# A change to a kernel

A Trainium2 kernel in Tile for eight cores. Each change is traced through the code before it is run; then its result is given, and at the end why.

## The inputs

From the reference program:

~~~python
kernel_name = 'mk_seq_preln_d1_jaxref_r8_a8c573'
_drawn_inputs = setup_float32
def setup_float32(seed: int=0):
    np.random.seed(seed)
    _w = jnp.asarray
    def _L0_attn_setup():
        import jax, jax.numpy as jnp
        import numpy as np
        B, T, E, H = (2, 256, 128, 16)
        D = E // H
        key = jax.random.key(0)
        k = jax.random.split(key, 6)
        return {'x': jax.random.normal(k[0], (B, T, E), dtype=jnp.float32), 'w_att_val': jax.random.normal(k[1], (H, D, D), dtype=jnp.float32) * (6.0 / D) ** 0.5, 'wv_w': jax.random.normal(k[2], (E, E), dtype=jnp.float32) * E ** (-0.5), 'wv_b': jnp.zeros((E,), dtype=jnp.float32), 'out_w': jax.random.normal(k[3], (E, E), dtype=jnp.float32) * E ** (-0.5), 'out_b': jnp.zeros((E,), dtype=jnp.float32)}
    _L0_attn_in = _L0_attn_setup()
    def _L0_ffn_setup():
        import jax, jax.numpy as jnp
        import numpy as np
        B, T, C, E, K, CAP, H = (8, 256, 128, 8, 2, 512, 512)
        key = jax.random.key(0)
        ks = jax.random.split(key, 6)
        s = 0.02
        return {'x': jax.random.normal(ks[0], (B, T, C), jnp.float32), 'rw1': s * jax.random.normal(ks[1], (C, H), jnp.float32), 'rb1': jnp.zeros((H,), jnp.float32), 'rw2': s * jax.random.normal(ks[2], (H, E), jnp.float32), 'rb2': jnp.zeros((E,), jnp.float32), 'ew1': s * jax.random.normal(ks[3], (E, C, H), jnp.float32), 'eb1': jnp.zeros((E, H), jnp.float32), 'ew2': s * jax.random.normal(ks[4], (E, H, C), jnp.float32), 'eb2': jnp.zeros((E, C), jnp.float32)}
    _L0_ffn_in = _L0_ffn_setup()
    _d = {'L0_attn_x': _L0_attn_in['x'], 'L0_attn_w_att_val': _L0_attn_in['w_att_val'], 'L0_attn_wv_w': _L0_attn_in['wv_w'], 'L0_attn_wv_b': _L0_attn_in['wv_b'], 'L0_attn_out_w': _L0_attn_in['out_w'], 'L0_attn_out_b': _L0_attn_in['out_b'], 'L0_ffn_rw1': _L0_ffn_in['rw1'], 'L0_ffn_rb1': _L0_ffn_in['rb1'], 'L0_ffn_rw2': _L0_ffn_in['rw2'], 'L0_ffn_rb2': _L0_ffn_in['rb2'], 'L0_ffn_ew1': _L0_ffn_in['ew1'], 'L0_ffn_eb1': _L0_ffn_in['eb1'], 'L0_ffn_ew2': _L0_ffn_in['ew2'], 'L0_ffn_eb2': _L0_ffn_in['eb2']}
    _x0 = _d['L0_attn_x']
    _d['L0_attn_x'] = jax.random.normal(jax.random.fold_in(jax.random.key(0), 1), (8, 512, 128), dtype=_x0.dtype)
    del _x0
    return _d
def setup_float32(seed=0):
    import zlib
    import numpy as np
    out = dict(_drawn_inputs(seed))
    spreads = {'L0_attn_wv_b': (0.0, 0.1),
     'L0_attn_out_b': (0.0, 0.1),
     'L0_ffn_rb1': (0.0, 0.1),
     'L0_ffn_rb2': (0.0, 0.1),
     'L0_ffn_eb1': (0.0, 0.757),
     'L0_ffn_eb2': (0.0, 0.1)}
    factors = {'L0_ffn_ew1': 2.693}
    for name, (base, spread) in spreads.items():
        noise = np.random.default_rng([zlib.crc32(name.encode()), seed]).standard_normal(out[name].shape)
        drawn = base * np.exp(spread * noise) if base else spread * noise
        out[name] = jnp.asarray(drawn.astype(out[name].dtype))
    for name, factor in factors.items():
        out[name] = (out[name] * factor).astype(out[name].dtype)
    return out
def setup_inputs():
    return {k: jnp.asarray(v).astype(jnp.bfloat16) for k, v in setup_float32(0).items()}
~~~

## The kernel

This version passes the check below.

~~~python
import numpy as np
import ml_dtypes
import concourse.bass as bass
import concourse.tile as tile
from concourse import mybir
from concourse.replica_groups import get_dma_mask_from_physical
from concourse.libnrt import CoreAddress, logical_to_physical_core_id
BF = mybir.dt.bfloat16
F32 = mybir.dt.float32
AF = mybir.ActivationFunctionType
OP = mybir.AluOpType
PSUM = bass.MemoryType.PSUM
def input_shard_spec():
    return {"L0_attn_x": (("core_a", "core_b", "hbm"), None, None)}
def kernel(tc, ins, outs):
    nc = tc.nc
    out = outs[0]
    x_d = ins["L0_attn_x"]
    NCH, NH, D, E, NE, HID = 4, 16, 8, 128, 8, 512
    cmat = np.zeros((128, 256), np.float32)
    cmat[:, 0:128] = np.eye(128)
    cmat[:, 128:256] = np.triu(np.ones((128, 128)), 1)
    cmat_d = nc.inline_tensor(cmat.astype(ml_dtypes.bfloat16), name="cmat")
    rk = np.zeros((8, 8, 128), np.float32)
    for p in range(8):
        rk[p, :p, :] = 1.0
    rk_d = nc.inline_tensor(rk, name="rankmask")
    RZ_MIN, RZ_MAX = 1e-30, 1e25
    ALL_OK = int(np.float32(2 * 128 * NCH * NH).view(np.int32))
    SCALE = 1.0 / float(np.sqrt(8.0))
    groups = [list(range(8))]
    with (
        tc.tile_pool(name="const", bufs=1) as cp,
        tc.tile_pool(name="pp", bufs=14) as pp,
        tc.tile_pool(name="hp", bufs=4) as hp,
        tc.tile_pool(name="wk", bufs=2) as wk,
        tc.tile_pool(name="sc", bufs=5, space=PSUM) as scp,
        tc.tile_pool(name="zp", bufs=1, space=PSUM) as zp,
        tc.tile_pool(name="mp", bufs=1, space=PSUM) as mp,
        tc.tile_pool(name="op", bufs=1, space=PSUM) as op_,
    ):
        xt = cp.tile([128, NCH, E], BF, name="xt")
        cm = cp.tile([128, 256], BF, name="cm")
        wbd = cp.tile([128, 4, 128], BF, name="wbd")
        wvn = cp.tile([128, 128], BF, name="wvn")
        won = cp.tile([128, 128], BF, name="won")
        wvb = cp.tile([128, 1], BF, name="wvb")
        outb = cp.tile([1, 128], BF, name="outb")
        rb2b = cp.tile([128, NE], BF, name="rb2b")
        wraw = cp.tile([128, 9, HID], BF, name="wraw")
        wlast = cp.tile([128, 9, HID], BF, name="wlast")
        w1 = cp.tile([128, 9, HID], BF, name="w1")
        w2 = cp.tile([128, NE, 4, E], BF, name="w2")
        rw2 = cp.tile([128, 4, NE], BF, name="rw2")
        b2b = cp.tile([128, NE, E], BF, name="b2b")
        rmask = cp.tile([8, 128], F32, name="rmask")
        ident, tri = cm[:, 0:128], cm[:, 128:256]
        rw1_d, ew1_d = ins["L0_ffn_rw1"], ins["L0_ffn_ew1"]
        xpad = cp.tile([128, NCH, NH, 32], BF, name="xpad")
        nc.gpsimd.memset(wbd[:].bitcast(mybir.dt.uint32), 0)
        nc.gpsimd.memset(xpad[:].bitcast(mybir.dt.uint32), 0)
        nc.gpsimd.memset(xpad[:, :, :, 8:9], 1.0)
        nc.sync.dma_start(out=xt[:], in_=x_d.rearrange("b (p c) e -> p (b c) e", c=NCH))
        nc.scalar.dma_start(out=cm[:], in_=cmat_d[:])
        nc.scalar.dma_start(out=wvn[:], in_=ins["L0_attn_wv_w"][:, :])
        watt = ins["L0_attn_w_att_val"].rearrange("(g j) d e -> j d g e", j=4)
        for j in range(4):
            nc.sync.dma_start(out=wbd[32 * j:32 * j + 8, :, 32 * j:32 * j + 8], in_=watt[j])
        nc.sync.dma_start(out=won[:], in_=ins["L0_attn_out_w"][:, :])
        nc.sync.dma_start(out=wvb[:], in_=ins["L0_attn_wv_b"].rearrange("(p o) -> p o", o=1))
        nc.sync.dma_start(out=outb[:], in_=ins["L0_attn_out_b"].rearrange("(o e) -> o e", o=1))
        nc.sync.dma_start(out=wraw[:, 0, :], in_=rw1_d[:, :])
        nc.sync.dma_start(out=wlast[:, 0, :], in_=rw1_d[127:128, :].broadcast_to([128, HID]))
        nc.sync.dma_start(out=wraw[:, 1:9, :], in_=ew1_d.rearrange("e c h -> c e h"))
        nc.sync.dma_start(
            out=wlast[:, 1:9, :],
            in_=ew1_d[:, 127:128, :].rearrange("e c h -> c e h").broadcast_to([128, NE, HID]),
        )
        nc.sync.dma_start(out=rw2[:], in_=ins["L0_ffn_rw2"].rearrange("(j p) e -> p j e", p=128))
        nc.sync.dma_start(
            out=rb2b[:], in_=ins["L0_ffn_rb2"].rearrange("(o e) -> o e", o=1).broadcast_to([128, NE]))
        nc.sync.dma_start(out=w2[:], in_=ins["L0_ffn_ew2"].rearrange("e (j p) c -> p e j c", p=128))
        nc.sync.dma_start(
            out=b2b[:],
            in_=ins["L0_ffn_eb2"].rearrange("(o e) c -> o e c", o=1).broadcast_to([128, NE, E]),
        )
        nc.sync.dma_start(out=w1[127:128, 0, :], in_=ins["L0_ffn_rb1"].rearrange("(o h) -> o h", o=1))
        nc.sync.dma_start(out=w1[127:128, 1:9, :], in_=ins["L0_ffn_eb1"].rearrange("(o e) h -> o e h", o=1))
        pid = nc.sync.partition_id()
        nc.sync.dma_start(out=rmask[:], in_=rk_d[bass.ds(pid, 1)].rearrange("o r m -> (o r) m"))
        cnt_sb = cp.tile([1, 8], F32, name="cnt_sb")
        cnt_all = cp.tile([8, 8], F32, name="cnt_all")
        mine = [cp.tile([128, E], BF, name=f"mine{c}") for c in range(NCH)]
        fin2 = [cp.tile([128, 8, 2, E], BF, name=f"fin{q}") for q in range(2)]
        fin = [fin2[c // 2][:, :, c % 2, :] for c in range(NCH)]
        dgs = [cp.tile([128, NE, 128], BF, name=f"dg{c}") for c in range(NCH)]
        ones_row = cp.tile([1, 128], BF, name="ones_row")
        ones_col = cp.tile([128, 1], BF, name="ones_col")
        eps = cp.tile([128, 1], F32, name="eps")
        vaug = cp.tile([128, NCH, NH, 9], BF, name="vaug")
        x2 = [cp.tile([128, 128], BF, name=f"x2_{i}") for i in range(2)]
        wz = cp.tile([128, 512], BF, name="wz")
        nc.vector.memset(wz[:], 0.0)
        nc.vector.memset(eps[:], 1e-5)
        mhalf = cp.tile([128, 1], F32, name="mhalf")
        nc.vector.memset(mhalf[:], -0.5)
        nc.vector.memset(ones_row[:], 1.0)
        nc.vector.memset(ones_col[:], 1.0)
        nc.gpsimd.memset(vaug[:, :, :, 8:9], 1.0)
        for i in range(2):
            nc.gpsimd.memset(x2[i][:, 127:128], 1.0)
        nc.scalar.preload_act_table_set("natural_log_exp_and_others")
        with tc.collective(replica_groups=groups, sems=5, shared_outs=[cnt_all[:]] + [f[:] for f in fin2]) as cc, tc.manual_schedule():
            s_cnt, *s_fin = cc.sems
            st = wk.tile([128, NCH, 6], F32, name="st")
            mv = wk.tile([128, NCH, 2], F32, name="mv")
            for c in range(NCH):
                nc.vector.bn_stats(out=st[:, c, :], in_=xt[:, c, :])
            for c in range(NCH):
                nc.vector.bn_aggr(out=mv[:, c, :], in_=st[:, c, :])
            lnv = wk.tile([128, NCH], F32, name="lnv")
            rstd = wk.tile([128, NCH], F32, name="rstd")
            nc.scalar.activation(lnv[:], mv[:, :, 1], AF.Ln, bias=eps[:])
            nc.scalar.activation(rstd[:], lnv[:], AF.Exp, scale=-0.5)
            xn = cp.tile([128, NCH, E], BF, name="xn")
            nmr = wk.tile([128, NCH], F32, name="nmr")
            nc.vector.scalar_tensor_tensor(
                out=nmr[:], in0=mv[:, :, 0], scalar=-1.0, in1=rstd[:], op0=OP.mult, op1=OP.mult)
            for c in range(3, NCH):
                nc.scalar.activation(
                    xpad[:, c, :, 0:8], xt[:, c, :].rearrange("p (h d) -> p h d", d=8), AF.Identity,
                    bias=nmr[:, c:c + 1], scale=rstd[:, c:c + 1])
            for c in range(3):
                nc.vector.tensor_scalar(
                    out=xpad[:, c, :, 0:8], in0=xt[:, c, :].rearrange("p (h d) -> p h d", d=8),
                    scalar1=mv[:, c, 0:1], scalar2=rstd[:, c:c + 1], op0=OP.subtract, op1=OP.mult,
                )
            def norm_x(c):
                nc.vector.tensor_scalar(
                    out=xn[:, c, :], in0=xt[:, c, :], scalar1=mv[:, c, 0:1], scalar2=rstd[:, c:c + 1],
                    op0=OP.subtract, op1=OP.mult,
                )
            xg = cp.tile([128, 4, 512], BF, name="xg")
            xw = cp.tile([128, 4, 512], BF, name="xw")
            wvo = cp.tile([128, 256], BF, name="wvo")
            wvT, woT = wvo[:, 0:128], wvo[:, 128:256]
            xT = cp.tile([128, 512], BF, name="xT")
            xres = cp.tile([128, NCH, E], F32, name="xres")
            cb = cp.tile([128, 128], F32, name="cb")
            x1 = cp.tile([128, NCH, E], F32, name="x1")
            x2T = cp.tile([128, NCH, 128], BF, name="x2T")
            yall = cp.tile([128, NCH, NE, E], BF, name="yall")
            mask = cp.tile([128, NCH, NE], BF, name="mask")
            gate = cp.tile([128, NCH, NE], F32, name="gate")
            lsa = cp.tile([128, NCH, NE], F32, name="lsa")
            mxa = cp.tile([128, NCH, NE], F32, name="mxa")
            ob = op_.tile([128, 512], F32, name="o")
            o_r = ob[:, 0:144].rearrange("p (h d) -> p h d", d=9)
            hop_a = ob[:, 144:208].bitcast(BF)
            hop_b = ob[:, 256:384]
            hop_c = ob[:, 384:392]
            def warm(n):
                t = mp.tile([128, 512], F32, name="m")
                for _ in range(n):
                    nc.tensor.matmul(t[:], lhsT=wz[:, 0:128], rhs=wz[:], start=True, stop=True)
            def pad(n):
                t = mp.tile([128, 92], F32, name="m")
                for _ in range(n):
                    nc.tensor.matmul(t[:], lhsT=wz[:, 0:128], rhs=wz[:, 0:92], start=True, stop=True)
            def group_t(g, t):
                for c in range(NCH):
                    nc.tensor.transpose(t[:, 128 * c:128 * c + 128], xpad[:, c, 4 * g:4 * g + 4, :], ident)
                nc.vector.tensor_copy(out=xg[:, g, :], in_=t)
            def xw_chunk(c, g0, g1, pool, name, act):
                t = pool.tile([128, 4, 128], F32, name=name)
                for g in range(g0, g1):
                    nc.tensor.matmul(
                        t[:, g, :], lhsT=wbd[:, g, :], rhs=xg[:, g, 128 * c:128 * c + 128], start=True, stop=True)
                gs, cs = slice(g0, g1), slice(128 * c, 128 * c + 128)
                if act:
                    nc.scalar.activation(xw[:, gs, cs], t[:, gs, :], AF.Copy)
                else:
                    nc.vector.tensor_copy(out=xw[:, gs, cs], in_=t[:, gs, :])
            pss, pts = {}, {}
            def burst(p):
                c, g = divmod(p, 4)
                for j in range(4):
                    pss[4 * p + j] = scp.tile([128, 4, 128], F32, name="s")
                for js in ((0, 0), (1, 0), (2, 0), (0, 1), (1, 1), (2, 1), (0, 2), (1, 2), (2, 2), (3, 0),
                           (0, 3), (1, 3), (2, 3), (3, 1), (3, 2), (3, 3)):
                    j, s = js
                    nc.tensor.matmul(
                        pss[4 * p + j][:, s, :],
                        lhsT=xg[32 * j:32 * j + 32, g, 128 * s:128 * s + 128],
                        rhs=xw[32 * j:32 * j + 32, g, 128 * c:128 * c + 128],
                        start=True, stop=True,
                    )
            def expo(m):
                pt = pts[m] = pp.tile([128, 4, 128], BF, name="p")
                nc.scalar.activation(pt[:], pss.pop(m)[:], AF.Exp, scale=SCALE)
            def pv(m):
                h = m % 16
                pt = pts.pop(m)
                for s in range(4):
                    nc.tensor.matmul(
                        o_r[:, h, :], lhsT=pt[:, s, :], rhs=vaug[:, s, h, :], start=(s == 0), stop=(s == 3))
            okt = cp.tile([128, 2, NCH, NH], BF, name="okt")
            flag = cp.tile([1, 1], F32, name="flag")
            lnt = {}
            def post(c):
                rz = wk.tile([128, NH, 1], F32, name="rz")
                nc.vector.reciprocal(out=rz[:], in_=o_r[:, :, 8:9])
                nc.gpsimd.tensor_scalar(out=okt[:, 0, c, :], in0=rz[:, :, 0], scalar1=RZ_MIN, scalar2=None, op0=OP.is_ge)
                nc.gpsimd.tensor_scalar(out=okt[:, 1, c, :], in0=rz[:, :, 0], scalar1=RZ_MAX, scalar2=None, op0=OP.is_le)
                on = wk.tile([128, NH, 8], BF, name="on")
                nc.vector.tensor_tensor(out=on[:], in0=o_r[:, :, 0:8], in1=rz[:].broadcast_to([128, NH, 8]), op=OP.mult)
                yield
                nc.tensor.transpose(hop_a, on[:].rearrange("p h d -> p (h d)"), ident)
                oT = wk.tile([128, 128], BF, name="oT")
                nc.vector.tensor_copy(out=oT[:], in_=hop_a)
                yield
                nc.tensor.matmul(hop_b, lhsT=oT[:], rhs=woT[:], start=True, stop=True)
                nc.vector.tensor_tensor(out=x1[:, c, :], in0=hop_b, in1=xres[:, c, :], op=OP.add)
                if c == 3:
                    yield
                st2 = wk.tile([128, 6], F32, name="st2")
                mv2 = lnt["mv2"] = wk.tile([128, 2], F32, name="mv2")
                nc.vector.bn_stats(out=st2[:], in_=x1[:, c, :])
                nc.vector.bn_aggr(out=mv2[:], in_=st2[:])
                (nc.gpsimd if c < 3 else nc.vector).tensor_scalar(
                    out=mv2[:, 1:2], in0=mv2[:, 1:2], scalar1=1e-5, scalar2=None, op0=OP.add)
                yield
                r2 = lnt["r2"] = wk.tile([128, 1], F32, name="r2")
                nc.gpsimd.tensor_tensor(out=r2[:], in0=mv2[:, 1:2], in1=mhalf[:], op=OP.pow)
                yield
                xx = x2[c % 2]
                nc.vector.tensor_scalar(
                    out=xx[:, 0:127], in0=x1[:, c, 0:127], scalar1=mv2[:, 0:1], scalar2=r2[:],
                    op0=OP.subtract, op1=OP.mult,
                )
                yield
                nc.tensor.transpose(hop_a, xx[:], ident)
                nc.vector.tensor_copy(out=x2T[:, c, :], in_=hop_a)
                yield
                hr = wk.tile([128, 4, 128], BF, name="hr")
                if c < 3:
                    z = zp.tile([128, 4, 128], F32, name="z")
                    for j in range(4):
                        nc.tensor.matmul(z[:, j, :], lhsT=w1[:, 0, 128 * j:128 * j + 128], rhs=x2T[:, c, :], start=True, stop=True)
                    nc.vector.tensor_scalar(out=hr[:], in0=z[:], scalar1=0.0, scalar2=None, op0=OP.max)
                else:
                    for q in range(2):
                        z = scp.tile([128, 2, 128], F32, name="s")
                        for j in range(2):
                            jj = 2 * q + j
                            nc.tensor.matmul(z[:, j, :], lhsT=w1[:, 0, 128 * jj:128 * jj + 128], rhs=x2T[:, c, :], start=True, stop=True)
                        if q == 0:
                            nc.vector.tensor_scalar(out=hr[:, 0:2, :], in0=z[:], scalar1=0.0, scalar2=None, op0=OP.max)
                        else:
                            nc.scalar.activation(hr[:, 2:4, :], z[:], AF.Relu)
                yield
                for j in range(4):
                    nc.tensor.matmul(hop_c, lhsT=hr[:, j, :], rhs=rw2[:, j, :], start=(j == 0), stop=(j == 3))
                ls = lsa[:, c, :]
                nc.vector.tensor_tensor(out=ls, in0=hop_c, in1=rb2b[:], op=OP.add)
                mx = mxa[:, c, :]
                nc.vector.max(out=mx, in_=ls)
                nc.vector.tensor_scalar(out=mask[:, c, :], in0=ls, scalar1=mx[:, 1:2], scalar2=None, op0=OP.is_ge)
            def gates():
                df = wk.tile([128, NCH, NE], F32, name="df")
                nc.gpsimd.tensor_tensor(
                    out=df[:], in0=lsa[:], in1=mxa[:, :, 0:1].broadcast_to([128, NCH, NE]), op=OP.subtract)
                ex = wk.tile([128, NCH, NE], F32, name="ex")
                nc.scalar.activation(ex[:], df[:], AF.Exp)
                eg = wk.tile([128, NCH, NE], F32, name="eg")
                nc.gpsimd.tensor_tensor(out=eg[:], in0=ex[:], in1=mask[:], op=OP.mult)
                sm = wk.tile([128, NCH, 1], F32, name="sm")
                nc.vector.reduce_sum(out=sm[:], in_=eg[:], axis=mybir.AxisListType.X)
                rs = wk.tile([128, NCH, 1], F32, name="rs")
                nc.vector.reciprocal(out=rs[:], in_=sm[:])
                nc.gpsimd.tensor_tensor(
                    out=gate[:], in0=eg[:], in1=rs[:].broadcast_to([128, NCH, NE]), op=OP.mult)
            def at(t, c):
                return t[:, bass.ds(c, 1), :].rearrange("p a b -> p (a b)")
            def safe_chunk(c, hidden):
                on = wk.tile([128, NH, 8], BF, name="on")
                mxp = wk.tile([128, 128], BF, name="mxp")
                nc.vector.memset(mxp[:], 0.0)
                cs = bass.ds(c * 128, 128)
                with tc.For_i(0, 4, 1) as g:
                    gx = wk.tile([128, 512], BF, name="gx")
                    gw = wk.tile([128, 128], BF, name="gw")
                    nc.vector.tensor_copy(out=gx[:], in_=at(xg, g))
                    nc.vector.tensor_copy(out=gw[:], in_=xw[:, bass.ds(g, 1), cs].rearrange("p a b -> p (a b)"))
                    for j in range(4):
                        js = slice(32 * j, 32 * j + 32)
                        t = scp.tile([128, 512], F32, name="s")
                        nc.tensor.matmul(t[:], lhsT=gw[js, :], rhs=gx[js, :], start=True, stop=True)
                        nc.vector.reduce_max(out=mxp[:, 32 * j + 8:32 * j + 9], in_=t[:], axis=mybir.AxisListType.X)
                    t = scp.tile([128, 128], BF, name="s")
                    nc.tensor.transpose(t[:], mxp[:], ident)
                    xs = wk.tile([128, 128], BF, name="xs")
                    nc.vector.tensor_tensor(out=xs[:], in0=gw[:], in1=t[:], op=OP.subtract)
                    po = scp.tile([128, 4, 9], F32, name="s")
                    for j in range(4):
                        js = slice(32 * j, 32 * j + 32)
                        t = scp.tile([128, 4, 128], F32, name="s")
                        for s in range(4):
                            nc.tensor.matmul(
                                t[:, s, :], lhsT=gx[js, 128 * s:128 * s + 128], rhs=xs[js, :],
                                start=True, stop=True)
                        pt = pp.tile([128, 4, 128], BF, name="p")
                        nc.scalar.activation(pt[:], t[:], AF.Exp, scale=SCALE)
                        for s in range(4):
                            nc.tensor.matmul(
                                po[:, j, :], lhsT=pt[:, s, :], rhs=at(vaug[:, s], 4 * g + j),
                                start=(s == 0), stop=(s == 3))
                    rz = wk.tile([128, 4, 1], F32, name="rz4")
                    nc.vector.reciprocal(out=rz[:], in_=po[:, :, 8:9])
                    nc.vector.tensor_tensor(
                        out=on[:, bass.ds(4 * g, 4), :], in0=po[:, :, 0:8], in1=rz[:].broadcast_to([128, 4, 8]), op=OP.mult)
                t = scp.tile([128, 128], BF, name="s")
                nc.tensor.transpose(t[:], on[:].rearrange("p h d -> p (h d)"), ident)
                oT = wk.tile([128, 128], BF, name="oT")
                nc.vector.tensor_copy(out=oT[:], in_=t[:])
                t = scp.tile([128, 128], F32, name="s")
                nc.tensor.matmul(t[:], lhsT=oT[:], rhs=woT[:], start=True, stop=True)
                xc = wk.tile([128, 128], F32, name="xc")
                nc.vector.tensor_tensor(out=xc[:], in0=t[:], in1=at(xres, c), op=OP.add)
                nc.vector.tensor_copy(out=at(x1, c), in_=xc[:])
                st2 = wk.tile([128, 6], F32, name="st2")
                mv2 = lnt["mv2"]
                nc.vector.bn_stats(out=st2[:], in_=xc[:])
                nc.vector.bn_aggr(out=mv2[:], in_=st2[:])
                nc.vector.tensor_scalar(out=mv2[:, 1:2], in0=mv2[:, 1:2], scalar1=1e-5, scalar2=None, op0=OP.add)
                r2 = lnt["r2"]
                nc.gpsimd.tensor_tensor(out=r2[:], in0=mv2[:, 1:2], in1=mhalf[:], op=OP.pow)
                nc.vector.tensor_scalar(
                    out=x2[0][:, 0:127], in0=xc[:, 0:127], scalar1=mv2[:, 0:1], scalar2=r2[:],
                    op0=OP.subtract, op1=OP.mult,
                )
                t = scp.tile([128, 128], BF, name="s")
                nc.tensor.transpose(t[:], x2[0][:], ident)
                xcT = wk.tile([128, 128], BF, name="xcT")
                nc.vector.tensor_copy(out=xcT[:], in_=t[:])
                nc.vector.tensor_copy(out=at(x2T, c), in_=xcT[:])
                hh = hp.tile([128, 4, 128], BF, name="h")
                hidden(hh, w1[:, 0, :], xcT[:])
                t = scp.tile([128, NE], F32, name="s")
                for j in range(4):
                    nc.tensor.matmul(t[:], lhsT=hh[:, j, :], rhs=rw2[:, j, :], start=(j == 0), stop=(j == 3))
                ls = wk.tile([128, NE], F32, name="ls")
                mx = wk.tile([128, NE], F32, name="mx")
                nc.vector.tensor_tensor(out=ls[:], in0=t[:], in1=rb2b[:], op=OP.add)
                nc.vector.max(out=mx[:], in_=ls[:])
                nc.vector.tensor_copy(out=at(lsa, c), in_=ls[:])
                nc.vector.tensor_copy(out=at(mxa, c), in_=mx[:])
                nc.vector.tensor_scalar(out=at(mask, c), in0=ls[:], scalar1=mx[:, 1:2], scalar2=None, op0=OP.is_ge)
                with tc.For_i(0, NE, 1) as e:
                    hh = hp.tile([128, 4, 128], BF, name="h")
                    hidden(hh, at(w1, e + 1), xcT[:])
                    t = scp.tile([128, E], F32, name="s")
                    for j in range(4):
                        nc.tensor.matmul(
                            t[:], lhsT=hh[:, j, :], rhs=at(w2[:, :, j], e), start=(j == 0), stop=(j == 3))
                    nc.vector.tensor_tensor(
                        out=at(yall[:].rearrange("p c e f -> p (c e) f"), c * 8 + e), in0=t[:], in1=at(b2b, e), op=OP.add)
            def safe(n1, n2):
                def hidden(hh, w, xT_):
                    z = scp.tile([128, 4, 128], F32, name="s")
                    for j in range(4):
                        nc.tensor.matmul(z[:, j, :], lhsT=w[:, 128 * j:128 * j + 128], rhs=xT_, start=True, stop=True)
                    nc.vector.tensor_scalar(out=hh[:], in0=z[:], scalar1=0.0, scalar2=None, op0=OP.max)
                with tc.For_i(0, NCH, 1) as c:
                    safe_chunk(c, hidden)
                begun = [(c, e, y) for c, e3, y in yq for e in range(e3 - 3, e3 + 1)]
                begun += [(i // 8, i % 8, ys[i // 8]) for i in range(n2 // 4 * 4, n2)]
                begun += [(i // 8, i % 8, None) for i in range(n2, n1)]
                for c, e, y in begun:
                    hh = hp.tile([128, 4, 128], BF, name="h") if y else hhs[8 * c + e]
                    hidden(hh, w1[:, 1 + e, :], x2T[:, c, :])
                    if y:
                        for j in range(4):
                            nc.tensor.matmul(y[:, e % 4, :], lhsT=hh[:, j, :], rhs=w2[:, e, j, :], start=(j == 0), stop=(j == 3))
            hhs, ys = {}, {}
            zs = {}
            yq = []
            def l1(i, pool, name, nw=0):
                c, e = divmod(i, 8)
                z = zs[i] = pool.tile([128, 4, 128], F32, name=name)
                for _ in range(nw):
                    nc.tensor.matmul(z[:, 0:3, :], lhsT=wz[:, 0:128], rhs=wz[:, 0:384], start=True, stop=True)
                for j in range(4):
                    nc.tensor.matmul(z[:, j, :], lhsT=w1[:, 1 + e, 128 * j:128 * j + 128], rhs=x2T[:, c, :], start=True, stop=True)
            def relu(i, act):
                hh = hhs[i] = hp.tile([128, 4, 128], BF, name="h")
                if act:
                    nc.scalar.activation(hh[:], zs.pop(i)[:], AF.Relu)
                else:
                    nc.vector.tensor_scalar(out=hh[:], in0=zs.pop(i)[:], scalar1=0.0, scalar2=None, op0=OP.max)
            def l2(i, pool, name):
                c, e = divmod(i, 8)
                if e % 4 == 0:
                    ys[c] = pool.tile([128, 4, E], F32, name=name)
                hh = hhs.pop(i)
                for j in range(4):
                    nc.tensor.matmul(ys[c][:, e % 4, :], lhsT=hh[:, j, :], rhs=w2[:, e, j, :], start=(j == 0), stop=(j == 3))
                if e % 4 == 3:
                    yq.append((c, e, ys[c]))
            def yevac():
                while yq:
                    c, e, y = yq.pop(0)
                    nc.vector.tensor_tensor(out=yall[:, c, e - 3:e + 1, :], in0=y[:], in1=b2b[:, e - 3:e + 1, :], op=OP.add)
            pad(46)
            group_t(0, scp.tile([128, 512], BF, name="s")[:])
            norm_x(0)
            xw_chunk(0, 0, 1, scp, "s", True)
            group_t(1, mp.tile([128, 512], BF, name="m")[:])
            burst(0)
            expo(0)
            xw_chunk(0, 1, 2, mp, "m", False)
            expo(1)
            tw = zp.tile([128, 512], F32, name="z")
            def warm_z(n):
                for _ in range(n):
                    nc.tensor.matmul(tw[:], lhsT=wz[:, 0:128], rhs=wz[:], start=True, stop=True)
            warm_z(1)
            group_t(2, mp.tile([128, 512], BF, name="m")[:])
            group_t(3, ob[:, 128:384].bitcast(BF))
            warm_z(1)
            norm_x(1)
            norm_x(2)
            norm_x(3)
            burst(1)
            xw_chunk(0, 2, 4, mp, "m", False)
            t = zp.tile([128, 512], BF, name="z")
            for c in range(NCH):
                nc.tensor.transpose(t[:, 128 * c:128 * c + 128], xn[:, c, :], ident)
            nc.vector.tensor_copy(out=xT[:], in_=t[:])
            expo(2)
            expo(3)
            expo(4)
            expo(5)
            warm(2)
            burst(2)
            tw = zp.tile([128, 512], F32, name="z")
            warm_z(1)
            twv = ob[:, 0:128].bitcast(BF)
            nc.tensor.transpose(twv[:, 0:128], wvn[:], ident)
            nc.tensor.transpose(twv[:, 128:256], won[:], ident)
            nc.vector.tensor_copy(out=wvo[:], in_=twv)
            warm_z(1)
            t = mp.tile([128, NCH, NH, 8], F32, name="m")
            for c in range(NCH):
                nc.tensor.matmul(t[:, c, :, :], lhsT=xT[:, 128 * c:128 * c + 128], rhs=wvT[:], start=True, stop=True)
            nc.vector.tensor_copy(out=vaug[:, :, :, 0:8], in_=t[:])
            warm_z(1)
            def fold(i, eng):
                eng.tensor_tensor(
                    out=w1[0:127, i, :], in0=wraw[0:127, i, :], in1=wlast[0:127, i, :], op=OP.subtract)
            fold(0, nc.gpsimd)
            def setup_res():
                t = mp.tile([128, 128], F32, name="m")
                nc.tensor.matmul(t[:], lhsT=wvb[:].broadcast_to([128, 128]), rhs=woT[:], start=True, stop=False)
                nc.tensor.matmul(t[:], lhsT=ones_row[:], rhs=outb[:], start=False, stop=True)
                nc.vector.tensor_copy(out=cb[:], in_=t[:])
                for c in range(NCH):
                    nc.gpsimd.tensor_tensor(out=xres[:, c, :], in0=xt[:, c, :], in1=cb[:], op=OP.add)
                for i in (2, 4):
                    fold(i, nc.gpsimd)
            WARM = {13: 2, 14: 1, 15: 1, 17: 1, 19: 1, 20: 1, 22: 1, 23: 1, 24: 1, 26: 1, 28: 1, 30: 1}
            HOPS = (2, 4, 5, 7, 10, 11, 13)
            gens = {}
            n1 = n2 = 0
            due = {}
            def hops(m, only):
                for c in list(gens):
                    d = m - 16 * (c + 1)
                    if d in HOPS and not only:
                        next(gens[c], None)
            for m in range(5, 64):
                j, p = m % 4, m // 4
                hops(m, True)
                if m + 1 < 64:
                    expo(m + 1)
                if j == 1 and 2 < p + 1 < 16:
                    burst(p + 1)
                if m == 9:
                    xw_chunk(1, 0, 4, zp, "z", False)
                    for i in range(8):
                        pv(i)
                elif m > 9 and j in (0, 2):
                    pv(m - 2)
                    pv(m - 1)
                if m >= 16 and m % 16 == 0:
                    gens[m // 16 - 1] = post(m // 16 - 1)
                    next(gens[m // 16 - 1])
                for i in due.pop(m, ()):
                    relu(i, False)
                hops(m, False)
                yevac()
                if m in (15, 19, 21, 23, 25):
                    fold({15: 1, 19: 3, 21: 5, 23: 7, 25: 8}[m], nc.vector)
                if m == 11:
                    setup_res()
                if m == 24:
                    fold(6, nc.gpsimd)
                if m in (28, 30):
                    nc.gpsimd.memset(fin2[m // 30][:].bitcast(mybir.dt.uint32), 0)
                if m in (14, 18):
                    xw_chunk({14: 2, 18: 3}[m], 0, 4, zp, "z", False)
                if m in WARM:
                    warm(WARM[m])
                if j in (0, 2) and n2 < n1 - 1:
                    l2(n2, mp, "m")
                    n2 += 1
                if m % 16 in (0, 2, 5, 8, 13) and 16 * (n1 // 8 + 1) + 12 <= m:
                    l1(n1, zp, "z", {13: 1 + m // 61, 56 - 48: m // 40}.get(m % 16, 0))
                    due.setdefault(min(63, m + 1), []).append(n1)
                    n1 += 1
            for i in due.pop(63, ()):
                relu(i, False)
            gen = post(3)
            pv(62)
            pv(63)
            next(gen)
            ybank = 0
            def start_unit(act):
                nonlocal n1
                l1(n1, scp, "s")
                relu(n1, act)
                n1 += 1
            def end_unit():
                nonlocal n2, ybank
                if n2 % 4 == 0:
                    ybank ^= 1
                l2(n2, *((zp, "z") if ybank else (mp, "m")))
                n2 += 1
            start_unit(True)
            while n2 < n1 - 1:
                end_unit()
            start_unit(True)
            def count_ok():
                t = scp.tile([1, 128], F32, name="s")[:]
                nc.tensor.matmul(t, lhsT=ones_col[:], rhs=okt[:].rearrange("p a c h -> p (a c h)"), start=True, stop=True)
                nc.vector.reduce_sum(out=flag[:], in_=t, axis=mybir.AxisListType.X)
            def units(n, flush):
                for i in range(n):
                    if n1 < 24:
                        start_unit(True)
                        if i == 0 and flush:
                            yevac()
                        if n1 - n2 > 2:
                            end_unit()
            next(gen)
            units(1, False)
            next(gen)
            count_ok()
            next(gen)
            units(3, True)
            next(gen)
            unsafe = nc.values_load(flag[:].bitcast(mybir.dt.int32)[0:1, 0:1])
            with tc.If(unsafe != ALL_OK, preferred_fallthrough_block=True):
                safe(n1, n2)
            next(gen)
            units(1, True)
            next(gen)
            units(1, False)
            next(gen)
            units(1, True)
            next(gen, None)
            def unit():
                if n1 < 32:
                    start_unit(True)
                if n1 - n2 > 2 or n1 == 32:
                    end_unit()
            unit()
            gates()
            yevac()
            unit()
            cps = ob[0:1, 400:408]
            for c in range(NCH):
                nc.tensor.matmul(cps, lhsT=ones_col[:], rhs=mask[:, c, :], start=(c == 0), stop=(c == 3))
            nc.vector.tensor_copy(out=cnt_sb[:], in_=cps)
            inc = cc.remote_dma_broadcast_einops(cnt_all[:], cnt_sb[:], remote_sem=s_cnt, repeat="R p c -> S (R p) c")
            cc.wait_inc(s_cnt, inc, acquire=[cnt_all[:]])
            unit()
            yevac()
            po = ob[:, 0:32].rearrange("p (c e) -> p c e", e=8)
            for cq in range(NCH):
                nc.tensor.matmul(
                    po, lhsT=tri, rhs=mask[:, cq:cq + 1, :].broadcast_to([128, NCH, NE]), start=(cq == 0), stop=False,
                )
            for cq in range(NCH):
                for c in range(cq + 1, NCH):
                    nc.tensor.matmul(po[:, c, :], lhsT=ident, rhs=mask[:, cq, :], start=False, stop=False)
            while n1 < 25:
                unit()
                yevac()
            nc.tensor.matmul(
                po, lhsT=rmask[:], rhs=cnt_all[:].unsqueeze(1).broadcast_to([8, NCH, NE]), start=False, stop=True)
            gk = wk.tile([128, NCH, NE], F32, name="gk")
            nc.vector.scalar_tensor_tensor(out=gk[:], in0=po, scalar=512.0, in1=gate[:], op0=OP.is_lt, op1=OP.mult)
            pfs = {}
            def diag(c, act):
                for e, k in enumerate(("VVVVVVPP", "VVVVVVPP", "VVVPPPAA", "VVPAAAAA")[c]):
                    if k == "A" and act:
                        nc.scalar.activation(dgs[c][:, e, :], ident, AF.Copy, scale=gk[:, c, e:e + 1])
                    elif k != "A" and not act:
                        (nc.vector if k == "V" else nc.gpsimd).tensor_scalar(
                            out=dgs[c][:, e, :], in0=ident, scalar1=gk[:, c, e:e + 1], scalar2=None, op0=OP.mult)
            def combine(c, e0, e1):
                if e0 == 0:
                    pfs[c] = scp.tile([128, E], F32, name="s")
                for e in range(e0, e1):
                    nc.tensor.matmul(pfs[c][:], lhsT=dgs[c][:, e, :], rhs=yall[:, c, e, :], start=(e == 0), stop=(e == NE - 1))
            def result(c):
                nc.vector.tensor_tensor(out=mine[c][:], in0=pfs[c][:], in1=x1[:, c, :], op=OP.add)
            diag(0, False)
            unit()
            yevac()
            diag(1, False)
            while n1 < 32:
                unit()
            yevac()
            diag(2, False)
            diag(3, False)
            diag(2, True)
            diag(3, True)
            combine(0, 0, 8)
            result(0)
            while n2 < 32:
                unit()
            combine(1, 0, 8)
            yevac()
            result(1)
            combine(2, 0, 8)
            result(2)
            combine(3, 0, 8)
            result(3)
            for arm in tc.SwitchCoreId([mybir.EngineType.Pool], n=128):
                r = arm.logical % 8
                if r == 0:
                    total = 0
                    for q in range(1, 8):
                        sender = logical_to_physical_core_id(arm.logical + q, 0)
                        total += bin(get_dma_mask_from_physical(sender, arm.pa.phys)).count("1")
                    for c in range(NCH):
                        cc.wait_inc(s_fin[c], total, acquire=[fin[c]])
                else:
                    tp = logical_to_physical_core_id(arm.logical - r, 0)
                    tgt = CoreAddress.from_physical(tp)
                    for c in range(NCH):
                        cc.remote_dma(
                            fin[c][:, r, :], mine[c][:], remote_sem=s_fin[c],
                            pid=tgt.pnc, routing_id=tgt.rid,
                            dma_engine_mask=get_dma_mask_from_physical(arm.pa.phys, tp),
                        )
            ov = out.rearrange("b (p c) e -> p b c e", c=NCH)
            for c in range(NCH):
                nc.scalar.dma_start(out=ov[:, 0, c, :], in_=mine[c][:])
            for q in range(2):
                nc.sync.dma_start(out=ov[:, 1:8, 2 * q:2 * q + 2, :], in_=fin2[q][:, 1:8, :, :])
~~~

## The check

Each version is built for the chip and then run in the instruction-level simulator with its race detector on. The run must end, and the outputs must be finite and agree with the reference within bounds. A version can fail by a data race, a semaphore race, a deadlock, NaN or inf, wrong values, a read of memory that it has not written, or a refusal by the build. The simulator fills memory that was never written with NaN and refuses most reads of bytes that still belong to an earlier tile. Tile gives a tile its slot at its first write; tiles of one tag take their slots in the order in which the code first writes them, while other ready work may be reordered; a deadlock over slots is found when the kernel is built.

## Change 1, to the kernel above

~~~diff
--- before.py
+++ after.py
@@ -557,7 +557,10 @@
             next(gen)
             count_ok()
             next(gen)
-            units(3, True)
+            units(2, True)
+            start_unit(False)
+            if n1 - n2 > 2:
+                end_unit()
             next(gen)
             unsafe = nc.values_load(flag[:].bitcast(mybir.dt.int32)[0:1, 0:1])
             with tc.If(unsafe != ALL_OK, preferred_fallthrough_block=True):
~~~

### Trace

1. The diff has one hunk.
   - `units(3, True)` becomes `units(2, True)`.
   - `start_unit(False)` is added. It touches one `scp` tile of tag "s", one `hp` tile of tag "h", and the index `n1`.
   - `if n1 - n2 > 2: end_unit()` is added. It touches the y bank (tags "z" or "m") and `n2`.
   - No semaphore, shape or remote transfer is named.

2. Is the guard `if n1 < 24` in `units`, which the inlined third trip lacks, ever needed here? The loop count of `l1` decides.
   - `if m % 16 in (0, 2, 5, 8, 13) and 16 * (n1 // 8 + 1) + 12 <= m` first holds at m=29, since the threshold is 28.
   - It then holds at 32, 34, 37, 40, 45, 48 and 50, giving n1=8. With threshold 44 it holds at 53, 56 and 61. At loop end n1=11.
   - `l2` runs under `n2 < n1 - 1`, before the `l1` of that trip: m=34, 36, 38, 42, 46, 50, 52, 54, 58, 62. At loop end n2=10.
   - After the loop, `start_unit(True)` gives n1=12, the `while` gives n2=11, and the next start gives n1=13. `units(1, False)` gives 14 and 12.
   - Old three trips: 15/13, 16/14, 17/15. New: two trips reach 16/14, then the added start gives 17, 17-14=3>2, so n2=15. The counts agree, and 16 < 24 makes the missing guard irrelevant.

3. Does the flush move? `if i == 0 and flush: yevac()` still runs in the first of the two trips. `l2(11)` had put (1, 7, ys[1]) in `yq`; that is flushed there. The added lines end with `l2(14)`, e=6, which appends nothing. The later `yq` contents stay the same.

4. What does the added start do? `l1(16, scp, "s")` has c=2, e=0 and reads `w1[:, 1]` and `x2T[:, 2, :]`.
   - `x2T[:, 2, :]` is written by `post(2)`, created at m=48; its transpose hop lies within HOPS (2..13), reached by m=61. `w1[:, 1]` is folded at m=15, with row 127 by DMA.
   - `relu(16, False)` takes the branch `nc.vector.tensor_scalar(out=hh[:], in0=zs.pop(i)[:], scalar1=0.0, scalar2=None, op0=OP.max)` instead of the `AF.Relu` activation.

5. Is that operand legal on VectorE? The input is one fp32 PSUM tile of 4x128 values, 2 KiB, one bank; the output is bf16 in SBUF. The Trainium skill's PSUM page lets VectorE read PSUM and limits narrow writes only into PSUM; this write goes to SBUF, and there is a single PSUM tensor input. max(z, 0) rounded to bf16 equals relu, so the numbers keep their meaning.

6. Does the moved write race with earlier users of the "h" slot? With `bufs=4`, tile 16 takes the place of tile 12.
   - Tile 12 was written by ScalarE and read by `l2(12)`, which ran in the first of the two trips (n2 12 to 13), before tile 16 in the code.
   - VectorE must wait on those PE reads, and those waited on the ScalarE write. These are tracked tile accesses, so the waits are generated. The question closes on `hhs.pop(i)` in `l2`.

7. Can the "s" bank collide? z(16) is written by TensorE and then read by VectorE. The next owner of that slot is a later `scp.tile`, whose first matmul depends on the release by this reader. Two live tiles never share a bank, so no collision arises.

8. Can the new VectorE position close a cycle? Under `tc.manual_schedule()` the printed order on VectorE is `mv2` add (c == 3), `yevac`, relu(16), then later work.
   - relu(16) waits on matmuls of `l1(16)`, whose slot needs only earlier readers. `l2(14)` follows and needs hh 14, written by ScalarE in the first trip.
   - r2 on GpSimd needs `mv2`, written before relu(16). `flag` was reduced in `count_ok()`, also before. All edges point backwards in the code, so no cycle forms.

9. Does the guarded arm see other tiles? `begun` depends on `yq`, n1=17 and n2=15, all unchanged. It rewrites `hhs[15]` and `hhs[16]` with `hidden`, on VectorE; tile 16 is now rewritten by its own first writer's engine. Both tiles exist and are live. Later, `l2(16)` reads hh 16 after the write, by tracked dependency.

10. Nothing found breaks an order, a bound or a value. The riskiest new access is the VectorE write of "h" tile 16 over the slot of tile 12, closed by `l2(12)` running earlier, with its PE reads tracked. The forecast is that the version passes, with one relu shifted from ScalarE to VectorE.

Verdict before the run: it passes the check (chance of passing: 96 in 100).

### Result

The version passed the check.

## Why change 1 passed

A near version deadlocked:

~~~text
concourse.bass_interp.DeadlockException: Deadlock detected!
Tile s_1461 (needed by I-1430, BassTileLoopBlock from kernel.py::374) is waiting for a slot of tag 's' (without tag= or offset=, a tile's tag is its name) of pool 'sc' (bufs=5); only 1 of that tag's slots is held (by s_1411), but this control-flow block can't start until as many are free as its body uses.
If the tiles on a line above must be live at the same time, raise bufs= for their tag or give some of them another tag.
Core 0 deadlocked waiting for tile slot s_1461 (space=PSUM, bytes=262144, tag=Some("s_sc_107")) in instruction I-1430
[cut]
~~~

From that version to this one:

~~~diff
--- before.py
+++ after.py
@@ -376,5 +376,5 @@
                 begun = [(c, e, y) for c, e3, y in yq for e in range(e3 - 3, e3 + 1)]
                 begun += [(i // 8, i % 8, ys[i // 8]) for i in range(n2 // 4 * 4, n2)]
-                begun += [(i // 8, i % 8, None) for i in range(n2, n1 - 1)]
+                begun += [(i // 8, i % 8, None) for i in range(n2, n1)]
                 for c, e, y in begun:
                     hh = hp.tile([128, 4, 128], BF, name="h") if y else hhs[8 * c + e]
@@ -383,12 +383,6 @@
                         for j in range(4):
                             nc.tensor.matmul(y[:, e % 4, :], lhsT=hh[:, j, :], rhs=w2[:, e, j, :], start=(j == 0), stop=(j == 3))
-                layer1(n1 - 1)
             hhs, ys = {}, {}
             zs = {}
-            def layer1(i):
-                c, e = divmod(i, 8)
-                for j in range(4):
-                    nc.tensor.matmul(
-                        zs[i][:, j, :], lhsT=w1[:, 1 + e, 128 * j:128 * j + 128], rhs=x2T[:, c, :], start=True, stop=True)
             yq = []
             def l1(i, pool, name, nw=0):
@@ -397,5 +391,6 @@
                 for _ in range(nw):
                     nc.tensor.matmul(z[:, 0:3, :], lhsT=wz[:, 0:128], rhs=wz[:, 0:384], start=True, stop=True)
-                layer1(i)
+                for j in range(4):
+                    nc.tensor.matmul(z[:, j, :], lhsT=w1[:, 1 + e, 128 * j:128 * j + 128], rhs=x2T[:, c, :], start=True, stop=True)
             def relu(i, act):
                 hh = hhs[i] = hp.tile([128, 4, 128], BF, name="h")
@@ -564,6 +559,5 @@
             next(gen)
             units(2, True)
-            l1(n1, scp, "s")
-            n1 += 1
+            start_unit(False)
             if n1 - n2 > 2:
                 end_unit()
@@ -572,5 +566,4 @@
             with tc.If(unsafe != ALL_OK, preferred_fallthrough_block=True):
                 safe(n1, n2)
-            relu(n1 - 1, True)
             next(gen)
             units(1, True)
~~~

The place most likely to break is not the "h" tile but the slots of tag "s" at the unsafe-path branch. `safe(n1, n2)` begins with `with tc.For_i(0, NCH, 1) as c:`, and `safe_chunk` takes many `scp` tiles named "s".

The rule comes from the message: a control-flow block "can't start until as many are free as its body uses". With `bufs=5` and only `s_1411` held, four slots were free and that was too few, so the body uses all five.

In the near version `l1(n1, scp, "s")` wrote z of unit 16 before the branch, while its only later reader, `relu(n1 - 1, True)`, stood after it. The slot could not be released until the block had run, and the block could not start until it was released. `s_1411` must be that z tile: its reader stands after the block, so its slot is held there, and the message counts only one slot held.

Here `start_unit(False)` issues `l1` and `relu` together, so `zs.pop(i)` is read before the `If` and the slot comes back. Earlier units and `count_ok` also finish reading their "s" tiles before it. The two live hidden tiles, 15 and 16, leave two of four "h" slots, which matches the two "h" tiles in the loop body. The original `units(3, True)` was protected the same way: `start_unit(True)` paired `l1` with `relu`.

On a chip. No chip run of this version is shown, and a pass in the simulator leaves that open.

The trace in hindsight. The forecast was right, but the reasons miss the main risk. Step 4's relu placed beside `l1` is the fact that decides; no step asks how many "s" slots the branch needs. Step 7 follows the slot only to the next tile's release, step 8 only edges between instructions, and step 10 names the "h" slot as riskiest.

Step 3 is false: "`l2(11)` had put (1, 7, ys[1]) in `yq`". `divmod(11, 8)` gives (1, 3), so the entry is (1, 3, ys[1]); the flush stands.

The counts in step 2 recompute correctly: 11 and 10 at loop end, 17 and 15 before the branch. The pass agrees with step 8's answer that no cycle forms, though that step did not count slots.

To carry over. When a matmul or its evacuation moves near a `tc.If` holding a loop, count for each tag the slots still held on entry by tiles that the loop body does not use against those the loop body uses, and, where the two together exceed `bufs`, check that enough of these holders have their last use before the block.
